# Offset starting values for the semaphores that pace the runtime-counted loops of the adjacency build and the layer-0 expert pass

A Trainium2 kernel in raw Bass, reviewed for correctness before it was run.

## The reference

~~~python
import numpy as np
import jax
import jax.numpy as jnp
def _softmax(x, axis=-1):
    return jax.nn.softmax(x, axis=axis)
def _gelu(x):
    return jax.nn.gelu(x, approximate=True)
def _silu(x):
    return jax.nn.silu(x)
def _sigmoid(x):
    return jax.nn.sigmoid(x)
def _layernorm(x, axis=-1, eps=1e-05):
    m = jnp.mean(x, axis=axis, keepdims=True)
    v = jnp.var(x, axis=axis, keepdims=True)
    return (x - m) / jnp.sqrt(v + eps)
def _scatter_add(tgt, idx, src, axis=0):
    return tgt.at[idx].add(src)
def _segment_sum(src, seg, n):
    return jax.ops.segment_sum(src, seg, n)
kernel_name = 'mk_gps_d2_gnn_r8_f01994'
def setup_inputs(seed: int=0):
    np.random.seed(seed)
    _w = jnp.asarray
    def _rec_inputs():
        import jax
        import jax.numpy as jnp
        _gk = jax.random.key(seed)
        x = -8.776e-05 + 1 * jax.random.normal(jax.random.fold_in(_gk, 1), (1250, 512), jnp.float32)
        src = jax.random.randint(jax.random.fold_in(_gk, 2), (20000,), 0, 1250, jnp.int32)
        dst = jax.random.randint(jax.random.fold_in(_gk, 3), (20000,), 0, 1250, jnp.int32)
        _o = jnp.argsort(dst, stable=True)
        src = src[_o]
        dst = dst[_o]
        return (x, src, dst)
    x, src, dst = _rec_inputs()
    def _L0_gnn_setup():
        import jax, jax.numpy as jnp
        import numpy as np
        N_NODES = 1250
        key = jax.random.key(seed)
        k1, k2, k3, k4, k5 = jax.random.split(key, 5)
        x = jax.random.normal(k1, (N_NODES, 512), dtype=jnp.float32)
        edge_index = jax.random.randint(k2, (2, 20000), 0, N_NODES, dtype=jnp.int64)
        W_l = jax.random.normal(k3, (512, 512), dtype=jnp.float32) * 0.04
        b_l = jax.random.normal(k4, (512,), dtype=jnp.float32) * 0.04
        W_r = jax.random.normal(k5, (512, 512), dtype=jnp.float32) * 0.04
        return {'x': x, 'edge_index': edge_index, 'W_l': W_l, 'b_l': b_l, 'W_r': W_r}
    _L0_gnn_all = _L0_gnn_setup()
    _L0_gnn_in = {k: v for k, v in _L0_gnn_all.items() if k in ('W_l', 'b_l', 'W_r')}
    del _L0_gnn_all
    def _L0_mix_setup():
        import jax, jax.numpy as jnp
        import numpy as np
        B, N, C = (8, 1024, 512)
        H = 8
        D = C // H
        EPS = 1e-06
        def _linear_attention(q, k, v):
            qf = jax.nn.elu(q) + 1.0
            kf = jax.nn.elu(k) + 1.0
            kv = jnp.einsum('bhnd,bhne->bhde', kf, v)
            z = jnp.einsum('bhnd,bhd->bhn', qf, kf.sum(axis=2))
            out = jnp.einsum('bhnd,bhde->bhne', qf, kv) / (z[..., None] + EPS)
            return out
        key = jax.random.key(seed)
        k1, k2, k3, k4 = jax.random.split(key, 4)
        x = jax.random.normal(k1, (B, N, C), dtype=jnp.float32)
        w_qkv = jax.random.normal(k2, (C, 3 * C), dtype=jnp.float32) * (1.0 / np.sqrt(C))
        w_proj = jax.random.normal(k3, (C, C), dtype=jnp.float32) * (1.0 / np.sqrt(C))
        b_proj = jax.random.normal(k4, (C,), dtype=jnp.float32) * 0.01
        return {'x': x, 'w_qkv': w_qkv, 'w_proj': w_proj, 'b_proj': b_proj}
    _L0_mix_all = _L0_mix_setup()
    _L0_mix_in = {k: v for k, v in _L0_mix_all.items() if k in ('w_qkv', 'w_proj', 'b_proj')}
    del _L0_mix_all
    def _L0_ffn_setup():
        import jax, jax.numpy as jnp
        import numpy as np
        B, S, D, E, H, TOP_K = (16, 512, 512, 8, 1024, 2)
        key = jax.random.key(seed)
        ks = jax.random.split(key, 6)
        x = jax.random.normal(ks[0], (B, S, D), jnp.float32)
        gate_w = jax.random.normal(ks[1], (D, E), jnp.float32) * 0.02
        gate_b = jnp.zeros((E,), jnp.float32)
        w1 = jax.random.normal(ks[2], (E, D, H), jnp.float32) * 0.02
        b1 = jnp.zeros((E, H), jnp.float32)
        w2 = jax.random.normal(ks[3], (E, H, D), jnp.float32) * 0.02
        b2 = jnp.zeros((E, D), jnp.float32)
        return {'x': x, 'gate_w': gate_w, 'gate_b': gate_b, 'w1': w1, 'b1': b1, 'w2': w2, 'b2': b2}
    _L0_ffn_all = _L0_ffn_setup()
    _L0_ffn_in = {k: v for k, v in _L0_ffn_all.items() if k in ('gate_w', 'gate_b', 'w1', 'b1', 'w2', 'b2')}
    del _L0_ffn_all
    def _L1_gnn_setup():
        import jax, jax.numpy as jnp
        import numpy as np
        def _gcn_conv(x, edge_index, W, b):
            N = x.shape[0]
            loops = jnp.arange(N, dtype=edge_index.dtype)
            src = jnp.concatenate([edge_index[0], loops])
            dst = jnp.concatenate([edge_index[1], loops])
            deg = jax.ops.segment_sum(jnp.ones_like(dst, dtype=x.dtype), dst, num_segments=N)
            dinv = jnp.where(deg > 0, jax.lax.rsqrt(deg), 0.0)
            norm = dinv[src] * dinv[dst]
            xw = x @ W
            msgs = norm[:, None] * xw[src]
            out = jax.ops.segment_sum(msgs, dst, num_segments=N)
            return out + b
        key = jax.random.key(seed)
        ks = jax.random.split(key, 8)
        N, E = (1250, 20000)
        IN, OUT, TC = (512, 512, 256)
        x = jax.random.normal(ks[0], (N, IN), dtype=jnp.float32)
        t_emb = jax.random.normal(ks[1], (TC,), dtype=jnp.float32)
        edge_index = jax.random.randint(ks[2], (2, E), 0, N, dtype=jnp.int64)
        W = jax.random.normal(ks[3], (IN, OUT), dtype=jnp.float32) / np.sqrt(IN)
        b = jnp.zeros((OUT,), dtype=jnp.float32)
        Wt = jax.random.normal(ks[4], (TC, OUT), dtype=jnp.float32) / np.sqrt(TC)
        bt = jnp.zeros((OUT,), dtype=jnp.float32)
        return {'x': x, 't_emb': t_emb, 'edge_index': edge_index, 'W': W, 'b': b, 'Wt': Wt, 'bt': bt}
    _L1_gnn_all = _L1_gnn_setup()
    _L1_gnn_in = {k: v for k, v in _L1_gnn_all.items() if k in ('t_emb', 'W', 'b', 'Wt', 'bt')}
    del _L1_gnn_all
    def _L1_mix_setup():
        import jax, jax.numpy as jnp
        import numpy as np
        key = jax.random.key(seed)
        k1, k2, k3 = jax.random.split(key, 3)
        B, S, E = (4, 512, 512)
        x = jax.random.normal(k1, (B, S, E), dtype=jnp.float32)
        lim_qkv = float(np.sqrt(6.0 / (E + 3 * E)))
        W_qkv = jax.random.uniform(k2, (3 * E, E), minval=-lim_qkv, maxval=lim_qkv, dtype=jnp.float32)
        b_qkv = jnp.zeros((3 * E,), dtype=jnp.float32)
        lim_out = float(np.sqrt(6.0 / (E + E)))
        W_out = jax.random.uniform(k3, (E, E), minval=-lim_out, maxval=lim_out, dtype=jnp.float32)
        b_out = jnp.zeros((E,), dtype=jnp.float32)
        return {'x': x, 'W_qkv': W_qkv, 'b_qkv': b_qkv, 'W_out': W_out, 'b_out': b_out}
    _L1_mix_all = _L1_mix_setup()
    _L1_mix_in = {k: v for k, v in _L1_mix_all.items() if k in ('W_qkv', 'b_qkv', 'W_out', 'b_out')}
    del _L1_mix_all
    def _L1_ffn_setup():
        import jax, jax.numpy as jnp
        import numpy as np
        B, S, D, E, O = (1024, 256, 512, 16, 512)
        key = jax.random.key(seed)
        k_x, k_wg, k_bg, k_we, k_be = jax.random.split(key, 5)
        scale_g = 1.0 / np.sqrt(D)
        scale_e = 1.0 / np.sqrt(D)
        return {'x': jax.random.normal(k_x, (B, S, D), dtype=jnp.float32), 'Wg': jax.random.uniform(k_wg, (D, E), jnp.float32, -scale_g, scale_g), 'bg': jax.random.uniform(k_bg, (E,), jnp.float32, -scale_g, scale_g), 'We': jax.random.uniform(k_we, (E, D, O), jnp.float32, -scale_e, scale_e), 'be': jax.random.uniform(k_be, (E, O), jnp.float32, -scale_e, scale_e)}
    _L1_ffn_all = _L1_ffn_setup()
    _L1_ffn_in = {k: v for k, v in _L1_ffn_all.items() if k in ('Wg', 'bg', 'We', 'be')}
    del _L1_ffn_all
    return {'x': x, 'src': src, 'dst': dst, 'L0_gnn_W_l': _L0_gnn_in['W_l'], 'L0_gnn_b_l': _L0_gnn_in['b_l'], 'L0_gnn_W_r': _L0_gnn_in['W_r'], 'L0_mix_w_qkv': _L0_mix_in['w_qkv'], 'L0_mix_w_proj': _L0_mix_in['w_proj'], 'L0_mix_b_proj': _L0_mix_in['b_proj'], 'L0_ffn_gate_w': _L0_ffn_in['gate_w'], 'L0_ffn_gate_b': _L0_ffn_in['gate_b'], 'L0_ffn_w1': _L0_ffn_in['w1'], 'L0_ffn_b1': _L0_ffn_in['b1'], 'L0_ffn_w2': _L0_ffn_in['w2'], 'L0_ffn_b2': _L0_ffn_in['b2'], 'L1_gnn_t_emb': _L1_gnn_in['t_emb'], 'L1_gnn_W': _L1_gnn_in['W'], 'L1_gnn_b': _L1_gnn_in['b'], 'L1_gnn_Wt': _L1_gnn_in['Wt'], 'L1_gnn_bt': _L1_gnn_in['bt'], 'L1_mix_W_qkv': _L1_mix_in['W_qkv'], 'L1_mix_b_qkv': _L1_mix_in['b_qkv'], 'L1_mix_W_out': _L1_mix_in['W_out'], 'L1_mix_b_out': _L1_mix_in['b_out'], 'L1_ffn_Wg': _L1_ffn_in['Wg'], 'L1_ffn_bg': _L1_ffn_in['bg'], 'L1_ffn_We': _L1_ffn_in['We'], 'L1_ffn_be': _L1_ffn_in['be']}
def reference(x, src, dst, L0_gnn_W_l, L0_gnn_b_l, L0_gnn_W_r, L0_mix_w_qkv, L0_mix_w_proj, L0_mix_b_proj, L0_ffn_gate_w, L0_ffn_gate_b, L0_ffn_w1, L0_ffn_b1, L0_ffn_w2, L0_ffn_b2, L1_gnn_t_emb, L1_gnn_W, L1_gnn_b, L1_gnn_Wt, L1_gnn_bt, L1_mix_W_qkv, L1_mix_b_qkv, L1_mix_W_out, L1_mix_b_out, L1_ffn_Wg, L1_ffn_bg, L1_ffn_We, L1_ffn_be):
    import jax
    import jax.numpy as jnp
    def _L0_gnn_ref(x, edge_index, W_l, b_l, W_r):
        import jax, jax.numpy as jnp
        import numpy as np
        N_NODES = 1250
        src, dst = (edge_index[0], edge_index[1])
        n = x.shape[0]
        summed = jax.ops.segment_sum(x[src], dst, num_segments=n)
        deg = jax.ops.segment_sum(jnp.ones_like(src, dtype=x.dtype), dst, num_segments=n)
        agg = summed / jnp.maximum(deg, 1.0)[:, None]
        out = agg @ W_l.T + b_l + x @ W_r.T
        out = jax.nn.relu(out)
        return out
    def _L0_mix_ref(x, w_qkv, w_proj, b_proj):
        import jax, jax.numpy as jnp
        import numpy as np
        B, N, C = (8, 1024, 512)
        H = 8
        D = C // H
        EPS = 1e-06
        def _linear_attention(q, k, v):
            qf = jax.nn.elu(q) + 1.0
            kf = jax.nn.elu(k) + 1.0
            kv = jnp.einsum('bhnd,bhne->bhde', kf, v)
            z = jnp.einsum('bhnd,bhd->bhn', qf, kf.sum(axis=2))
            out = jnp.einsum('bhnd,bhde->bhne', qf, kv) / (z[..., None] + EPS)
            return out
        b, n, c = x.shape
        qkv = x @ w_qkv
        qkv = qkv.reshape(b, n, 3, H, D).transpose(2, 0, 3, 1, 4)
        q, k, v = (qkv[0], qkv[1], qkv[2])
        attn = _linear_attention(q, k, v)
        y = attn.transpose(0, 2, 1, 3).reshape(b, n, c)
        return y @ w_proj + b_proj
    def _L0_ffn_ref(x, gate_w, gate_b, w1, b1, w2, b2):
        import jax, jax.numpy as jnp
        import numpy as np
        B, S, D, E, H, TOP_K = (16, 512, 512, 8, 1024, 2)
        orig_shape = x.shape
        xf = x.reshape(-1, orig_shape[-1])
        T = xf.shape[0]
        n_experts = gate_w.shape[-1]
        scores = jax.nn.softmax(xf @ gate_w + gate_b, axis=-1)
        top_w, top_i = jax.lax.top_k(scores, TOP_K)
        top_w = top_w / top_w.sum(axis=-1, keepdims=True)
        combine = jnp.zeros((T, n_experts), xf.dtype).at[jnp.arange(T)[:, None], top_i].add(top_w)
        out = jnp.zeros_like(xf)
        for e in range(n_experts):
            h = jax.nn.gelu(xf @ w1[e] + b1[e], approximate=False)
            out = out + combine[:, e:e + 1] * (h @ w2[e] + b2[e])
        return out.reshape(orig_shape)
    def _L1_gnn_ref(x, t_emb, edge_index, W, b, Wt, bt):
        import jax, jax.numpy as jnp
        import numpy as np
        def _gcn_conv(x, edge_index, W, b):
            N = x.shape[0]
            loops = jnp.arange(N, dtype=edge_index.dtype)
            src = jnp.concatenate([edge_index[0], loops])
            dst = jnp.concatenate([edge_index[1], loops])
            deg = jax.ops.segment_sum(jnp.ones_like(dst, dtype=x.dtype), dst, num_segments=N)
            dinv = jnp.where(deg > 0, jax.lax.rsqrt(deg), 0.0)
            norm = dinv[src] * dinv[dst]
            xw = x @ W
            msgs = norm[:, None] * xw[src]
            out = jax.ops.segment_sum(msgs, dst, num_segments=N)
            return out + b
        h = _gcn_conv(x, edge_index, W, b)
        time_emb = t_emb @ Wt + bt
        return h + time_emb
    def _L1_mix_ref(x, W_qkv, b_qkv, W_out, b_out):
        import jax, jax.numpy as jnp
        import numpy as np
        B, S, E = x.shape
        H = 8
        D = E // H
        qkv = x @ W_qkv.T + b_qkv
        qkv = qkv.reshape(B, S, H, 3 * D)
        q, k, v = jnp.split(qkv, 3, axis=-1)
        q = jax.nn.sigmoid(q)
        k = jax.nn.sigmoid(k)
        i = jnp.sum(q * jnp.sum(k, axis=1, keepdims=True), axis=3, keepdims=True)
        o = jnp.sum(k * jnp.sum(q, axis=1, keepdims=True), axis=3, keepdims=True)
        i_hat = jnp.sum(q * jnp.sum(k / o, axis=1, keepdims=True), axis=3, keepdims=True)
        o_hat = jnp.sum(k * jnp.sum(q / i, axis=1, keepdims=True), axis=3, keepdims=True)
        vw = v * jax.nn.softmax(o_hat, axis=1)
        kv = jnp.einsum('bshd,bshe->bsde', k, vw)
        r = jnp.einsum('bshd,bsde->bshe', q / i, kv) * jax.nn.sigmoid(i_hat)
        values = r.reshape(B, S, E)
        return values @ W_out.T + b_out
    def _L1_ffn_ref(x, Wg, bg, We, be):
        import jax, jax.numpy as jnp
        import numpy as np
        B, S, D, E, O = (1024, 256, 512, 16, 512)
        scores = jax.nn.softmax(jnp.mean(x, axis=1) @ Wg + bg, axis=-1)
        idx = jnp.argmax(scores, axis=-1)
        gate = jnp.take_along_axis(scores, idx[:, None], axis=-1)
        W_sel = We[idx]
        b_sel = be[idx]
        y = jnp.einsum('bsd,bdo->bso', x, W_sel) + b_sel[:, None, :]
        return gate[:, :, None] * y
    edge_index = jnp.stack([src, dst])
    xn = _layernorm(x, axis=-1)
    x = x + _L0_gnn_ref(xn, edge_index, L0_gnn_W_l, L0_gnn_b_l, L0_gnn_W_r) + _L0_mix_ref(xn[None], L0_mix_w_qkv, L0_mix_w_proj, L0_mix_b_proj)[0]
    x = x + _L0_ffn_ref(_layernorm(x, axis=-1)[None], L0_ffn_gate_w, L0_ffn_gate_b, L0_ffn_w1, L0_ffn_b1, L0_ffn_w2, L0_ffn_b2)[0]
    xn = _layernorm(x, axis=-1)
    x = x + _L1_gnn_ref(xn, L1_gnn_t_emb, edge_index, L1_gnn_W, L1_gnn_b, L1_gnn_Wt, L1_gnn_bt) + _L1_mix_ref(xn[None], L1_mix_W_qkv, L1_mix_b_qkv, L1_mix_W_out, L1_mix_b_out)[0]
    x = x + _L1_ffn_ref(_layernorm(x, axis=-1)[None], L1_ffn_Wg, L1_ffn_bg, L1_ffn_We, L1_ffn_be)[0]
    return x
_drawn_inputs = setup_inputs
def setup_inputs(seed=0):
    import zlib
    import numpy as np
    out = dict(_drawn_inputs(seed))
    spreads = {'L0_ffn_gate_b': (0.0, 0.1),
     'L0_ffn_b1': (0.0, 0.459),
     'L0_ffn_b2': (0.0, 0.1),
     'L1_gnn_b': (0.0, 0.1),
     'L1_gnn_bt': (0.0, 0.1),
     'L1_mix_b_qkv': (0.0, 2.0),
     'L1_mix_b_out': (0.0, 0.1)}
    factors = {'L0_mix_b_proj': 6.069,
     'L1_mix_W_qkv': 200.0,
     'L1_mix_W_out': 200.0,
     'L1_ffn_be': 34.892,
     'L1_ffn_bg': 8.0}
    for name, (base, spread) in spreads.items():
        noise = np.random.default_rng([zlib.crc32(name.encode()), seed]).standard_normal(out[name].shape)
        drawn = base * np.exp(spread * noise) if base else spread * noise
        out[name] = jnp.asarray(drawn.astype(out[name].dtype))
    for name, factor in factors.items():
        out[name] = (out[name] * factor).astype(out[name].dtype)
    return out
~~~

## The kernel before

This version passed the check below.

Parts that the change does not touch are left out, as marked.

~~~python
from contextlib import ExitStack
import numpy as np
import concourse.bass as bass
from concourse import mybir
ALU = mybir.AluOpType
ACT = mybir.ActivationFunctionType
AX = mybir.AxisListType
F32 = mybir.dt.float32
F16 = mybir.dt.float16
BF16 = mybir.dt.bfloat16
I32 = mybir.dt.int32
U32 = mybir.dt.uint32
N, D, EDGES = 1250, 512, 20000
P = 128
TP = 125
NT = N // TP
KB = D // P
CHUNKS = [(0, 500), (500, 500), (1000, 250)]
PAIRS = EDGES // (2 * TP)
H, HD = 8, 64
E0, F0, SLOT = 8, 1024, 128
FB = F0 // P
SLOTS = (2 * N - E0) // SLOT + E0 + 1
SLOTS_SURE = 2 * N // SLOT + 1
E1 = 16
EPS_LN, EPS_ATT = 1e-5, 1e-6
GROUP = 10
GW = GROUP * H
GROUPS = N // GROUP
BATCH = 5
BIG = 1000.0
HALF = NT // 2
# ... lines 33 to 39 left out
class Chain:
    def __init__(self, eng, count):
        self.eng, self.count = eng, count
    def __call__(self, ins):
        self.eng.wait_ge(self.count.sem, self.count.add(ins))
def blocks(w):
    return w.rearrange("(b p) n -> p b n", p=P)
def build(nc, t):
    with ExitStack() as top:
        def sb(name, shape, dt=F32, scope=top):
            return scope.enter_context(nc.sbuf_tensor(name, shape, dt))
        def sem(name):
            return top.enter_context(nc.semaphore(name))
        bank = top.enter_context(nc.psum_tensor("bank", [P, 8, 512], F32))
# ... lines 54 to 77 left out
        slots_x = nc.dram_tensor("slots_x", (SLOTS * SLOT, D), F32, kind="Internal").ap()
        slots_y = nc.dram_tensor("slots_y", (SLOTS * SLOT, D), F32, kind="Internal").ap()
# ... lines 80 to 85 left out
        def layernorm(block, which):
            base = which * NT
            @block.vector
            def _(dve):
                chain = Chain(dve, dve_n)
                for i in range(NT):
                    if which == 0:
                        dve.wait_ge(s_x[i // HALF], 16)
                    nc.vector.bn_stats(stats[:, i], x_res[:, i]).then_inc(s_bn, 1)
                    dve.wait_ge(s_bn, base + i + 1)
                    ins = nc.vector.bn_aggr(moments[:, i], stats[:, i])
                    if i % HALF == HALF - 1:
# ... lines 98 to 108 left out
            def _(pe):
                if which == 0:
                    pe.wait_ge(s_const, 16 * N_CONST)
                for i in range(NT):
                    pe.wait_ge(s_normed, base + i + 1)
                    if i >= 2:
                        pe.wait_ge(s_evac, base + i - 1)
                    for b in range(KB):
                        ins = nc.tensor.transpose(bank[:, i % 2, b * P:b * P + TP], xn_r[:, i, b * P:(b + 1) * P],
# ... lines 118 to 120 left out
            def _(act):
# ... lines 122 to 125 left out
                for i in range(NT):
                    act.wait_ge(s_turned, base + i + 1)
                    nc.scalar.copy(xn_c[:, :, i * TP:(i + 1) * TP],
                                   bank[:, i % 2, :].rearrange("p (b n) -> p b n", b=KB)[:, :, 0:TP]).then_inc(s_evac, 1)
        N_CONST = 7
# ... lines 131 to 135 left out
        with ExitStack() as scope:
# ... lines 137 to 149 left out
            s_hot = [sem("onehot_ready_0"), sem("onehot_ready_1")]
            s_used = [sem("onehot_used_0"), sem("onehot_used_1")]
            s_adj = sem("window_copied")
            s_plan, s_edge_f = sem("plan_ready"), sem("edges_as_floats")
            s_span = sem("span_ready")
            s_spanp = sem("span_turned")
            with nc.Block() as block:
# ... lines 157 to 159 left out
                                                    (headmask, t["c_headmask"]), (tokmask, t["c_tokmask"]),
                                                    (iota, t["c_iota"]), (smallc, t["c_small"])]):
                        sp.dma_start(dst[:], src).then_inc(s_const, 16)
                    for n, name in enumerate(("src", "dst")):
                        sp.dma_start(edge_i[:, n], t[name].rearrange("(u e) -> u e", e=2 * TP)).then_inc(s_edges, 16)
                    sp.dma_start(wqkv, blocks(t["L0_mix_w_qkv"])).then_inc(s_w0, 16)
                    for dst, name in ((w_l, "L0_gnn_W_l"), (w_r, "L0_gnn_W_r"), (w_proj, "L0_mix_w_proj")):
                        sp.dma_start(dst[:], blocks(t[name])).then_inc(s_w0, 16)
                    for dst, name in ((b_l, "L0_gnn_b_l"), (b_proj, "L0_mix_b_proj")):
                        sp.dma_start(dst[:], t[name].partition_broadcast(TP)).then_inc(s_w0, 16)
                    sp.wait_ge(s_zero, 1)
                    fill = slots_x[0:SLOTS * SLOT].rearrange("(p a) d -> p (a d)", p=P)
                    width = 4 * D
                    for c in range(SLOTS // 4):
                        sp.dma_start(fill[:, c * width:(c + 1) * width], zeros[:]).then_inc(s_zfill, 16)
                    spare = slots_y[SLOTS_SURE * SLOT:].rearrange("(p a) d -> p (a d)", p=P)
                    for c in range((SLOTS - SLOTS_SURE) // 4):
                        sp.dma_start(spare[:, c * width:(c + 1) * width], zeros[:]).then_inc(s_zfill, 16)
                    sp.wait_ge(s_zfill, 16 * ((2 * SLOTS - SLOTS_SURE) // 4))
                @block.scalar
                def _(act):
                    for c in range(2):
                        act.dma_start(x_res[:, c * HALF:(c + 1) * HALF],
                                      t["x"].rearrange("(t p) d -> p t d", p=TP)[:, c * HALF:(c + 1) * HALF]).then_inc(s_x[c], 16)
                @block.gpsimd
                def _(pool):
                    nc.gpsimd.memset(zeros[:], 0.0).then_inc(s_zero, 1)
            with nc.Block() as block:
                layernorm(block, 0)
            with nc.Block() as block:
                @block.vector
                def _(dve):
                    chain = Chain(dve, dve_n)
                    nc.vector.memset(zeros16[:], 0.0)
                    chain(nc.vector.memset(ones16[:], 1.0))
                    dve.wait_ge(s_edges, 32)
                    nc.vector.tensor_copy(edge_f[:], edge_i[:]).then_inc(s_edge_f, 1)
                    dve.wait_ge(s_edge_f, 1)
                    chain(nc.vector.tensor_reduce(span[:, 0:1], edge_f[:, 1], AX.X, ALU.min))
                    chain(nc.vector.tensor_reduce(span[:, 1:2], edge_f[:, 1], AX.X, ALU.max))
                    for m in range(2):
                        nc.vector.tensor_scalar(span_w[:, m], ones[0:PAIRS, 0:NT], span[:, m:m + 1], None,
                                                ALU.mult).then_inc(s_span, 1)
                    dve.wait_ge(s_spanp, 1)
                    spans = bank[0:NT, 1, :]
                    w_first, w_last = smallc[0:NT, 0:1], smallc[0:NT, 1:2]
                    pair_no = smallc[0:NT, 8:8 + PAIRS]
                    chain(nc.vector.tensor_scalar(fl1[:], spans[:, P:P + PAIRS], w_first, None, ALU.is_ge))
                    chain(nc.vector.scalar_tensor_tensor(fl2[:], spans[:, 0:PAIRS], w_last, fl1[:], ALU.is_le, ALU.mult))
                    chain(nc.vector.scalar_tensor_tensor(key[:], pair_no, -BIG, fl2[:], ALU.add, ALU.mult))
                    chain(nc.vector.tensor_reduce(plan[:, 0:1], key[:], AX.X, ALU.min))
                    chain(nc.vector.scalar_tensor_tensor(key[:], pair_no, 1.0, fl2[:], ALU.add, ALU.mult))
                    chain(nc.vector.tensor_reduce(plan[:, 1:2], key[:], AX.X, ALU.max))
                    chain(nc.vector.tensor_scalar(plan[:, 0:1], plan[:, 0:1], BIG, PAIRS - 1.0, ALU.add, ALU.min))
                    chain(nc.vector.tensor_tensor(plan[:, 2:3], plan[:, 1:2], plan[:, 0:1], ALU.subtract))
                    nc.vector.tensor_scalar(plan[:, 2:3], plan[:, 2:3], 1.0, None, ALU.max).then_inc(s_span, 1)
                    dve.wait_ge(s_spanp, 2)
                    chain(nc.vector.tensor_copy(plan[:, 3:4], bank[0:NT, 2, 0:1]))
                    for m in range(2):
                        chain(nc.vector.tensor_copy(edge_c[:, m, :, 0:PAIRS], bank[0:TP, 0, :].rearrange(
                            "p (m j u) -> p m j u", m=2, j=2)[:, m, :, 0:PAIRS]))
                    nc.vector.tensor_copy(plan_i[:], plan[:]).then_inc(s_plan, 1)
                    dve.wait_ge(s_plan, 1)
                    for w in range(NT):
                        first = dve.value_load(plan_i[w:w + 1, 0:1], min_val=0, max_val=PAIRS - 1)
                        count = dve.value_load(plan_i[w:w + 1, 2:3], min_val=1, max_val=PAIRS)
                        base = dve.value_load(plan_i[w:w + 1, 3:4], min_val=0, max_val=NT * PAIRS)
                        with dve.Fori(0, count) as i:
                            for j in range(2):
                                dve.wait_ge(s_used[j], base + i)
                                nc.vector.tensor_scalar(onehot_dst[:, j], iota[0:TP, w * TP:(w + 1) * TP],
                                                        edge_c[:, 1, j, bass.ds(first + i, 1)], None,
                                                        ALU.is_equal).then_inc(s_hot[j], 1)
                                nc.vector.tensor_scalar(onehot_src[:, j], iota[0:TP, :],
                                                        edge_c[:, 0, j, bass.ds(first + i, 1)], None,
                                                        ALU.is_equal).then_inc(s_hot[j], 1)
                @block.tensor
                def _(pe):
                    pe.wait_ge(s_edge_f, 1)
                    for m in range(2):
                        for j in range(2):
                            nc.tensor.transpose(bank[0:TP, 0, (2 * m + j) * P:(2 * m + j) * P + PAIRS],
                                                edge_f[:, m, j * TP:(j + 1) * TP], ident[0:PAIRS, 0:PAIRS])
                    pe.wait_ge(s_span, 2)
                    for m in range(2):
                        ins = nc.tensor.matmul(bank[0:NT, 1, m * P:m * P + PAIRS], span_w[:, m],
                                               ident[0:PAIRS, 0:PAIRS], start=True, stop=True)
                    ins.then_inc(s_spanp, 1)
                    pe.wait_ge(s_span, 3)
                    nc.tensor.matmul(bank[0:NT, 2, 0:1], before[0:NT, 0:NT], plan[:, 2:3],
                                     start=True, stop=True).then_inc(s_spanp, 1)
                    pe.wait_ge(s_plan, 1)
                    for w in range(NT):
                        count = pe.value_load(plan_i[w:w + 1, 2:3], min_val=1, max_val=PAIRS)
                        base = pe.value_load(plan_i[w:w + 1, 3:4], min_val=0, max_val=NT * PAIRS)
                        bk = 3 * (w % 2) if w else 3 * (w % 2)
                        if w >= 2:
                            pe.wait_ge(s_adj, w - 1)
                        for b in range(3):
                            nc.tensor.matmul(bank[0:TP, bk + b, :], zeros16[0:TP, 0:TP], zeros16[0:TP, :],
                                             start=True, stop=False, skip_group_check=True)
                        with pe.Fori(0, count) as i:
                            for j in range(2):
                                pe.wait_ge(s_hot[j], 2 * (base + i) + 2)
                                nc.tensor.matmul(bank[0:TP, bk + 2, 2 * P - 1:2 * P], onehot_dst[:, j], ones16[0:TP, 0:1],
                                                 start=False, stop=False, skip_group_check=True)
                                for s in range(NT):
                                    ins = nc.tensor.matmul(
                                        bank[0:TP, bk + s // 4, (s % 4) * P:(s % 4) * P + TP],
                                        onehot_src[:, j, s * TP:(s + 1) * TP], onehot_dst[:, j],
                                        start=False, stop=False, skip_group_check=True)
                                ins.then_inc(s_used[j], 1)
                @block.scalar
                def _(act):
                    act.wait_ge(s_plan, 1)
                    for w in range(NT):
                        count = act.value_load(plan_i[w:w + 1, 2:3], min_val=1, max_val=PAIRS)
                        base = act.value_load(plan_i[w:w + 1, 3:4], min_val=0, max_val=NT * PAIRS)
                        bk = 3 * (w % 2)
                        act.wait_ge(s_used[1], base + count)
                        win = bank[0:TP, bk:bk + 3, :].rearrange("p b (r n) -> p (b r) n", n=P)
                        nc.scalar.copy(adj_t[:, :, w * TP:(w + 1) * TP], win[:, 0:NT, 0:TP])
                        nc.scalar.copy(deg[:, w:w + 1], win[:, NT - 1, P - 1:P]).then_inc(s_adj, 1)
        with ExitStack() as scope:
            agg = wqkv0[:, 0:KB * N].rearrange("p (b n) -> p b n", b=KB)
            q_c = sb("q_c", [P, KB, N], scope=scope)
            qtmp = sb("qtmp", [P, 2, 512], scope=scope)
            kv_r = sb("kv_r", [TP, 2, 2 * D], scope=scope)
            ksum = sb("ksum", [P, KB], scope=scope)
            ksum_h = sb("ksum_h", [P, KB, P], scope=scope)
            kv_h = sb("kv_h", [P, KB, P], scope=scope)
            kvw = w_proj
            rdeg = sb("rdeg", [TP, NT], scope=scope)
            s_q, s_kv, s_min, s_exp, s_qf = (sem(n) for n in ("q_ready", "kv_ready", "min_ready", "exp_ready", "q_feature"))
            s_kf, s_vc, s_acc, s_agg, s_aggc, s_z, s_qz = (sem(n) for n in (
                "k_feature", "v_copied", "kv_summed", "agg_ready", "agg_copied", "z_ready", "q_scaled"))
            s_kvh, s_kvw, s_kvwc, s_out, s_outc = (sem(n) for n in ("kv_masked", "kvw_ready", "kvw_copied", "out_ready", "out_used"))
            s_bp = sem("bias_added")
            NQ = KB * len(CHUNKS)
            with nc.Block() as block:
                @block.gpsimd
                def _(pool):
                    pool.wait_ge(s_w0, 96)
                    for i in range(NT):
                        nc.gpsimd.tensor_tensor(x_res[:, i], x_res[:, i], b_proj[:], ALU.add).then_inc(s_bp, 1)
                @block.tensor
                def _(pe):
                    pe.wait_ge(s_w0, 96)
                    n = 0
                    for m in range(KB):
                        for a, w in CHUNKS:
                            if n >= 2:
                                pe.wait_ge(s_qf, n - 1)
                            for b in range(KB):
                                ins = nc.tensor.matmul(bank[:, n % 2, 0:w], wqkv[:, b, m * P:(m + 1) * P], xn_c[:, b, a:a + w],
                                                       start=b == 0, stop=b == KB - 1)
                            ins.then_inc(s_q, 1)
                            n += 1
                    def kv_sums(i):
                        pe.wait_ge(s_kf, i + 1)
                        pe.wait_ge(s_vc, i + 1)
                        k, v = kv_r[:, i % 2, 0:D], kv_r[:, i % 2, D:2 * D]
                        for m in range(KB):
                            nc.tensor.matmul(bank[:, 6, m * P:(m + 1) * P], v[:, m * P:(m + 1) * P], k[:, m * P:(m + 1) * P],
                                             start=i == 0 and m == 0, stop=i == NT - 1, skip_group_check=True)
                        for m in range(KB):
                            ins = nc.tensor.matmul(bank[:, 7, m:m + 1], k[:, m * P:(m + 1) * P], ones[0:TP, 0:1],
                                                   start=i == 0 and m == 0, stop=i == NT - 1, skip_group_check=True)
                        ins.then_inc(s_acc, 1)
                    for i in range(NT):
                        if i >= 2:
                            pe.wait_ge(s_kf, i - 1)
                            pe.wait_ge(s_vc, i - 1)
                        for g in range(2):
                            for b in range(KB):
                                ins = nc.tensor.matmul(bank[0:TP, 2 + 2 * (i % 2) + g, :], xn_c[:, b, i * TP:(i + 1) * TP],
                                                       wqkv[:, b, (1 + g) * D:(2 + g) * D], start=b == 0, stop=b == KB - 1)
                            ins.then_inc(s_kv, 1)
                        if i >= 1:
                            kv_sums(i - 1)
                    kv_sums(NT - 1)
                    n = 0
                    for m in range(KB):
                        for a, w in CHUNKS:
                            if n < 2:
                                pe.wait_ge(s_qf, NQ)
                            else:
                                pe.wait_ge(s_aggc, n - 1)
                            for s in range(NT):
# ... lines 349 to 453 left out
        with ExitStack() as moe:
# ... lines 455 to 462 left out
            s_w = [sem(f"expert_loaded_{e}") for e in range(E0)]
            s_hd, s_gelu, s_yd, s_ye, s_yst, s_xl, s_xt, s_xr = (sem(n) for n in (
                "hidden_ready", "gelu_ready", "y_ready", "y_added", "y_stored", "slot_loaded", "slot_turned", "slot_columns"))
            def load_expert(eng, e):
# ... lines 467 to 471 left out
            with ExitStack() as scope:
# ... lines 473 to 484 left out
                with nc.Block() as block:
# ... lines 486 to 504 left out
                    def _(dve):
                        chain = Chain(dve, dve_n)
                        V = nc.vector
# ... lines 508 to 524 left out
                            chain(V.tensor_reduce(best, probs, AX.X, ALU.max))
                            chain(V.tensor_tensor(ex[:], probs, over_e(best), ALU.is_equal))
                            chain(V.scalar_tensor_tensor(ky[:], ex[:], -float(E0), iota_e, ALU.mult, ALU.add))
                            chain(V.tensor_reduce(mx[:], ky[:], AX.X, ALU.min))
                            chain(V.tensor_tensor(hot, ky[:], over_e(mx[:]), ALU.is_equal))
                        pick(pr[:], r1[:], oh1[:])
                        chain(V.scalar_tensor_tensor(p2[:], oh1[:], -2.0, pr[:], ALU.mult, ALU.add))
                        pick(p2[:], r2[:], oh2[:])
                        V.tensor_tensor(m01[:], oh1[:], oh2[:], ALU.add).then_inc(s_oh, 1)
                        chain(V.tensor_tensor(sm[:], r1[:], r2[:], ALU.add))
                        chain(V.reciprocal(sm[:], sm[:]))
                        chain(V.tensor_tensor(choice[:, 0], r1[:], sm[:], ALU.mult))
                        chain(V.tensor_tensor(choice[:, 1], r2[:], sm[:], ALU.mult))
                        chain(V.memset(tot[:, 0], 0.0))
                        dve.wait_ge(s_pre, 1)
                        for i in range(NT):
                            chain(V.tensor_tensor(tot[:, i + 1], tot[:, i], bank[0:TP, 2, i * E0:(i + 1) * E0], ALU.add))
                        steps = smallc[0:TP, 144:144 + NT].unsqueeze(1).to_broadcast([TP, E0, NT])
                        chain(V.tensor_tensor(gt[:], tot[:, NT].unsqueeze(2).to_broadcast([TP, E0, NT]), steps, ALU.is_gt))
                        chain(V.tensor_reduce(tbl[:, 0, 0:E0], gt[:], AX.X, ALU.add))
                        chain(V.tensor_scalar(tbl[:, 0, 0:E0], tbl[:, 0, 0:E0], 1.0, None, ALU.max))
                        chain(V.memset(tbl[:, 1, 0:1], 0.0))
                        chain(V.memset(tbl[:, 0, E0:E0 + 1], 0.0))
                        for e in range(E0):
                            chain(V.tensor_tensor(tbl[:, 1, e + 1:e + 2], tbl[:, 1, e:e + 1], tbl[:, 0, e:e + 1], ALU.add))
                        chain(V.tensor_copy(table_i[:], tbl[0:1]))
                        pre = bank[0:TP, 1, 0:NT * E0].rearrange("p (t e) -> p t e", e=E0)
                        chain(V.tensor_tensor(rank[:], tot[:, 0:NT], pre, ALU.add))
                        chain(V.scalar_tensor_tensor(rank[:], over_t(tbl[:, 1, 0:E0]), float(SLOT), rank[:], ALU.mult, ALU.add))
                        for c, hot in enumerate((oh1, oh2)):
                            chain(V.tensor_tensor(ky[:], hot[:], rank[:], ALU.mult))
                            chain(V.tensor_reduce(place[:, c], ky[:], AX.X, ALU.add))
                        V.tensor_copy(place_i[:], place[:]).then_inc(s_pl, 1)
                    @block.scalar
                    def _(act):
                        act.wait_ge(s_oh, 1)
                        act_n.add(nc.scalar.activation(pr[:], pr[:], ACT.Exp))
                    @block.gpsimd
                    def _(pool):
                        pool.wait_ge(s_pl, 1)
                        for i in range(NT):
                            for c in range(2):
                                pool.indirect_dma_start(
                                    out=slots_x, out_offset=bass.IndirectOffsetOnAxis(ap=place_i[:, c, i:i + 1], axis=0),
                                    in_=xn_r[:, i], in_offset=None).then_inc(s_sc, 16)
                        pool.wait_ge(s_sc, 16 * 2 * NT)
            with ExitStack() as scope:
                s_free, s_stored = sem("expert_buffers_free"), sem("results_stored")
                slot_r = sb("slot_r", [P, D], scope=scope)
                slot_c = sb("slot_c", [P, KB, P], scope=scope)
                hid = sb("hid", [P, FB, P], scope=scope)
                y_sb = sb("y_sb", [P, D], scope=scope)
                hid_p = bank[:, 4:8, 0:P]
                turn_p = bank[:, 2, :].rearrange("p (b n) -> p b n", b=KB)
                y_p = bank[:, 3, :]
                def expert_slots(eng, e):
                    count = eng.value_load(table_i[0:1, 0, e:e + 1], min_val=1, max_val=NT)
                    base = eng.value_load(table_i[0:1, 1, e:e + 1], min_val=0, max_val=SLOTS - 1)
                    return count, base
                def slot_rows(dram, g):
                    if not isinstance(g, int):
                        g = nc.s_assert_within(g, 0, SLOTS - 1, skip_runtime_bounds_check_because=(
                            "the experts' slots number SLOTS - 1 at most, as their sizes sum to 2 N"))
                    return dram.rearrange("(s p) d -> s p d", p=SLOT)[bass.ds(g, 1)].rearrange("a p d -> (a p) d")
                with nc.Block() as block:
                    @block.gpsimd
                    def _(pool):
                        for e in range(2, E0):
                            count, base = expert_slots(pool, e - 2)
                            pool.wait_ge(s_ye, base + count)
                            pool.sem_inc(s_free, 1)
                            pool.wait_ge(s_free, e - 1)
                            load_expert(pool, e)
                    @block.sync
                    def _(sp):
                        sp.dma_start(slot_r[:], slot_rows(slots_x, 0)).then_inc(s_xl, 16)
                        for e in range(E0):
                            count, base = expert_slots(sp, e)
                            with sp.Fori(0, count) as i:
                                g = base + i
                                sp.wait_ge(s_xt, g + 1)
                                sp.dma_start(slot_r[:], slot_rows(slots_x, g + 1)).then_inc(s_xl, 16)
                                sp.wait_ge(s_ye, g + 1)
                                sp.dma_start(slot_rows(slots_y, g), y_sb[:]).then_inc(s_yst, 16)
                        total = sp.value_load(table_i[0:1, 1, E0:E0 + 1], min_val=E0, max_val=SLOTS - 1)
                        sp.wait_ge(s_yst, 16 * total)
                        sp.sem_inc(s_stored, 1)
                        sp.wait_ge(s_stored, 1)
                    @block.tensor
                    def _(pe):
                        def turn(g):
                            pe.wait_ge(s_xl, 16 * (g + 1))
                            for b in range(KB):
                                ins = nc.tensor.transpose(turn_p[:, b], slot_r[:, b * P:(b + 1) * P], ident[:])
                            ins.then_inc(s_xt, 1)
                        turn(0)
                        for e in range(E0):
                            q = e % 2
                            pe.wait_ge(s_w[e], 64)
                            count, base = expert_slots(pe, e)
                            with pe.Fori(0, count) as i:
                                g = base + i
                                pe.wait_ge(s_xr, g + 1)
                                for f in range(FB):
                                    if f >= 4:
                                        pe.wait_ge(s_gelu, g * FB + f - 3)
                                    for b in range(KB):
                                        ins = nc.tensor.matmul(hid_p[:, f % 4], w1_sb[:, q, b, f * P:(f + 1) * P], slot_c[:, b],
                                                               start=b == 0, stop=b == KB - 1)
                                    ins.then_inc(s_hd, 1)
                                turn(g + 1)
                                pe.wait_ge(s_ye, g)
                                for f in range(FB):
                                    pe.wait_ge(s_gelu, g * FB + f + 1)
                                    ins = nc.tensor.matmul(y_p, hid[:, f], w2_sb[:, q, f], start=f == 0, stop=f == FB - 1)
                                ins.then_inc(s_yd, 1)
                    @block.scalar
                    def _(act):
                        for e in range(E0):
                            q = e % 2
                            act.wait_ge(s_w[e], 64)
                            count, base = expert_slots(act, e)
                            with act.Fori(0, count) as i:
                                g = base + i
                                act.wait_ge(s_yd, g)
                                for f in range(FB):
                                    act.wait_ge(s_hd, g * FB + f + 1)
                                    nc.scalar.activation(hid[:, f], hid_p[:, f % 4], ACT.Gelu,
                                                         bias=b1_sb[:, q, f:f + 1]).then_inc(s_gelu, 1)
                    @block.vector
                    def _(dve):
                        dve.wait_ge(s_xt, 1)
                        nc.vector.tensor_copy(slot_c[:], turn_p).then_inc(s_xr, 1)
                        for e in range(E0):
                            q = e % 2
                            dve.wait_ge(s_w[e], 64)
                            count, base = expert_slots(dve, e)
                            with dve.Fori(0, count) as i:
                                g = base + i
                                dve.wait_ge(s_xt, g + 2)
                                nc.vector.tensor_copy(slot_c[:], turn_p).then_inc(s_xr, 1)
                                dve.wait_ge(s_yd, g + 1)
                                dve.wait_ge(s_yst, 16 * g)
                                nc.vector.tensor_tensor(y_sb[:], y_p, b2_sb[:, q], ALU.add).then_inc(s_ye, 1)
            with ExitStack() as scope:
                got = sb("got", [TP, 4, D], scope=scope)
                s_got = [sem(f"gathered_{q}") for q in range(4)]
                s_mix = sem("gathered_used")
                with nc.Block() as block:
                    @block.gpsimd
                    def _(pool):
                        for n in range(2 * NT):
                            i, c = n // 2, n % 2
                            if n >= 4:
                                pool.wait_ge(s_mix, n - 3)
                            pool.indirect_dma_start(
                                out=got[:, n % 4], out_offset=None, in_=slots_y,
                                in_offset=bass.IndirectOffsetOnAxis(ap=place_i[:, c, i:i + 1], axis=0)).then_inc(s_got[n % 4], 16)
                    @block.vector
                    def _(dve):
                        for n in range(2 * NT):
                            i, c = n // 2, n % 2
                            dve.wait_ge(s_got[n % 4], 16 * (n // 4 + 1))
                            nc.vector.scalar_tensor_tensor(x_res[:, i], got[:, n % 4], choice[:, c, i:i + 1], x_res[:, i],
                                                           ALU.mult, ALU.add).then_inc(s_mix, 1)
                            dve.wait_ge(s_mix, n + 1)
        with ExitStack() as layer1:
            qi = sb("qi", [P, H * N], scope=layer1)
            qi_h = qi[:].rearrange("p (h n) -> p h n", h=H)
            wqkv1 = qi[:, 0:KB * 3 * D].rearrange("p (b n) -> p b n", b=KB)
            w_out = sb("w_out", [P, KB, D], scope=layer1)
            bias_c = sb("bias_c", [P, H + KB], scope=layer1)
            s_w1l, s_wg = sem("layer1_mix_weights"), sem("layer1_gnn_weights")
            with ExitStack() as scope:
                w_g = sb("w_g", [P, KB, D], scope=scope)
                w_t = sb("w_t", [P, 2, D], scope=scope)
                t_emb = sb("t_emb", [P, 2], scope=scope)
                t_rep = sb("t_rep", [P, 2, TP], scope=scope)
                bias3 = sb("bias3", [TP, 3, D], scope=scope)
                bias_r = sb("bias_r", [TP, D], scope=scope)
                dinv = sb("dinv", [TP, NT], scope=scope)
                xw = sb("xw", [TP, NT, D], scope=scope)
                utmp = bias3
                s_dinv, s_te, s_xw, s_xwc, s_hop, s_hopc, s_trep, s_b3 = (sem(n) for n in (
                    "dinv_ready", "time_ready", "xw_ready", "xw_copied", "hop_ready", "hop_used", "time_repeated", "bias_summed"))
                with nc.Block() as block:
                    layernorm(block, 2)
                    @block.sync
                    def _(sp):
                        sp.dma_start(w_g[:], blocks(t["L1_gnn_W"])).then_inc(s_wg, 16)
                        sp.dma_start(w_t[:], blocks(t["L1_gnn_Wt"])).then_inc(s_wg, 16)
                        sp.dma_start(t_emb[:], t["L1_gnn_t_emb"]).then_inc(s_wg, 16)
                        for c, name in enumerate(("L1_gnn_b", "L1_gnn_bt", "L1_mix_b_out")):
                            sp.dma_start(bias3[:, c], t[name].partition_broadcast(TP)).then_inc(s_wg, 16)
                        sp.dma_start(wqkv1, blocks(t["L1_mix_W_qkv"])).then_inc(s_w1l, 16)
                        sp.dma_start(w_out[:], blocks(t["L1_mix_W_out"])).then_inc(s_w1l, 16)
                        sp.dma_start(bias_c[:], t["L1_mix_b_qkv"]).then_inc(s_w1l, 16)
                with nc.Block() as block:
                    @block.tensor
                    def _(pe):
                        pe.wait_ge(s_wg, 96)
                        for i in range(NT):
                            if i >= 2:
                                pe.wait_ge(s_xwc, i - 1)
                            for b in range(KB):
                                ins = nc.tensor.matmul(bank[0:TP, i % 2, :], xn_c[:, b, i * TP:(i + 1) * TP], w_g[:, b],
                                                       start=b == 0, stop=b == KB - 1)
                            ins.then_inc(s_xw, 1)
                        pe.wait_ge(s_trep, 1)
                        for b in range(2):
                            ins = nc.tensor.matmul(bank[0:TP, 2, :], t_rep[:, b], w_t[:, b], start=b == 0, stop=b == 1)
                        ins.then_inc(s_te, 1)
# ... lines 737 to 776 left out
            with ExitStack() as scope:
# ... lines 778 to 802 left out
                with nc.Block() as block:
# ... lines 804 to 864 left out
                    def _(dve):
                        chain = Chain(dve, dve_n)
                        V = nc.vector
# ... lines 868 to 904 left out
                with nc.Block() as block:
                    NB = GROUPS // BATCH
# ... lines 907 to 971 left out
            with ExitStack() as scope:
# ... lines 973 to 990 left out
                with nc.Block() as block:
# ... lines 992 to 1021 left out
                    def _(dve):
                        chain = Chain(dve, dve_n)
                        V = nc.vector
# ... lines 1025 to 1066 left out
def kernel(**inputs):
# ... lines 1068 to 1081 left out
    for name, v in a.items():
        v = np.ascontiguousarray(v)
        arrays["in_" + name] = v
        t[name] = nc.dram_tensor("in_" + name, v.shape, mybir.dt.from_np(v.dtype), kind="ExternalInput").ap()
    t["out"] = nc.dram_tensor("out_x", (N, D), F32, kind="ExternalOutput").ap()
# ... lines 1087 to 1090 left out
~~~

## The change

Several waits inside loops with runtime trip counts had a target of zero on their first trip, because the buffer they guard starts out free. The change gives each such semaphore one opening credit from the engine that owns it: `s_used[0]`, `s_used[1]` and `s_yd` from the tensor engine, `s_ye` from the vector engine, and `s_yst` (16, one store's worth) from the sync engine. Every wait on these semaphores is raised by the same amount. The pacing of one-hot buffers, hidden blocks, `y_p` and `y_sb` stays as it was, with every wait now naming a real increment.

~~~diff
--- before.py
+++ after.py
@@ -225,17 +225,19 @@
                         count = dve.value_load(plan_i[w:w + 1, 2:3], min_val=1, max_val=PAIRS)
                         base = dve.value_load(plan_i[w:w + 1, 3:4], min_val=0, max_val=NT * PAIRS)
                         with dve.Fori(0, count) as i:
                             for j in range(2):
-                                dve.wait_ge(s_used[j], base + i)
+                                dve.wait_ge(s_used[j], base + i + 1)
                                 nc.vector.tensor_scalar(onehot_dst[:, j], iota[0:TP, w * TP:(w + 1) * TP],
                                                         edge_c[:, 1, j, bass.ds(first + i, 1)], None,
                                                         ALU.is_equal).then_inc(s_hot[j], 1)
                                 nc.vector.tensor_scalar(onehot_src[:, j], iota[0:TP, :],
                                                         edge_c[:, 0, j, bass.ds(first + i, 1)], None,
                                                         ALU.is_equal).then_inc(s_hot[j], 1)
                 @block.tensor
                 def _(pe):
+                    for j in range(2):
+                        pe.sem_inc(s_used[j], 1)
                     pe.wait_ge(s_edge_f, 1)
                     for m in range(2):
                         for j in range(2):
                             nc.tensor.transpose(bank[0:TP, 0, (2 * m + j) * P:(2 * m + j) * P + PAIRS],
@@ -275,9 +277,9 @@
                     for w in range(NT):
                         count = act.value_load(plan_i[w:w + 1, 2:3], min_val=1, max_val=PAIRS)
                         base = act.value_load(plan_i[w:w + 1, 3:4], min_val=0, max_val=NT * PAIRS)
                         bk = 3 * (w % 2)
-                        act.wait_ge(s_used[1], base + count)
+                        act.wait_ge(s_used[1], base + count + 1)
                         win = bank[0:TP, bk:bk + 3, :].rearrange("p b (r n) -> p (b r) n", n=P)
                         nc.scalar.copy(adj_t[:, :, w * TP:(w + 1) * TP], win[:, 0:NT, 0:TP])
                         nc.scalar.copy(deg[:, w:w + 1], win[:, NT - 1, P - 1:P]).then_inc(s_adj, 1)
         with ExitStack() as scope:
@@ -590,25 +592,26 @@
                     @block.gpsimd
                     def _(pool):
                         for e in range(2, E0):
                             count, base = expert_slots(pool, e - 2)
-                            pool.wait_ge(s_ye, base + count)
+                            pool.wait_ge(s_ye, base + count + 1)
                             pool.sem_inc(s_free, 1)
                             pool.wait_ge(s_free, e - 1)
                             load_expert(pool, e)
                     @block.sync
                     def _(sp):
+                        sp.sem_inc(s_yst, 16)
                         sp.dma_start(slot_r[:], slot_rows(slots_x, 0)).then_inc(s_xl, 16)
                         for e in range(E0):
                             count, base = expert_slots(sp, e)
                             with sp.Fori(0, count) as i:
                                 g = base + i
                                 sp.wait_ge(s_xt, g + 1)
                                 sp.dma_start(slot_r[:], slot_rows(slots_x, g + 1)).then_inc(s_xl, 16)
-                                sp.wait_ge(s_ye, g + 1)
+                                sp.wait_ge(s_ye, g + 2)
                                 sp.dma_start(slot_rows(slots_y, g), y_sb[:]).then_inc(s_yst, 16)
                         total = sp.value_load(table_i[0:1, 1, E0:E0 + 1], min_val=E0, max_val=SLOTS - 1)
-                        sp.wait_ge(s_yst, 16 * total)
+                        sp.wait_ge(s_yst, 16 * total + 16)
                         sp.sem_inc(s_stored, 1)
                         sp.wait_ge(s_stored, 1)
                     @block.tensor
                     def _(pe):
@@ -616,8 +619,9 @@
                             pe.wait_ge(s_xl, 16 * (g + 1))
                             for b in range(KB):
                                 ins = nc.tensor.transpose(turn_p[:, b], slot_r[:, b * P:(b + 1) * P], ident[:])
                             ins.then_inc(s_xt, 1)
+                        pe.sem_inc(s_yd, 1)
                         turn(0)
                         for e in range(E0):
                             q = e % 2
                             pe.wait_ge(s_w[e], 64)
@@ -632,9 +636,9 @@
                                         ins = nc.tensor.matmul(hid_p[:, f % 4], w1_sb[:, q, b, f * P:(f + 1) * P], slot_c[:, b],
                                                                start=b == 0, stop=b == KB - 1)
                                     ins.then_inc(s_hd, 1)
                                 turn(g + 1)
-                                pe.wait_ge(s_ye, g)
+                                pe.wait_ge(s_ye, g + 1)
                                 for f in range(FB):
                                     pe.wait_ge(s_gelu, g * FB + f + 1)
                                     ins = nc.tensor.matmul(y_p, hid[:, f], w2_sb[:, q, f], start=f == 0, stop=f == FB - 1)
                                 ins.then_inc(s_yd, 1)
@@ -645,15 +649,16 @@
                             act.wait_ge(s_w[e], 64)
                             count, base = expert_slots(act, e)
                             with act.Fori(0, count) as i:
                                 g = base + i
-                                act.wait_ge(s_yd, g)
+                                act.wait_ge(s_yd, g + 1)
                                 for f in range(FB):
                                     act.wait_ge(s_hd, g * FB + f + 1)
                                     nc.scalar.activation(hid[:, f], hid_p[:, f % 4], ACT.Gelu,
                                                          bias=b1_sb[:, q, f:f + 1]).then_inc(s_gelu, 1)
                     @block.vector
                     def _(dve):
+                        dve.sem_inc(s_ye, 1)
                         dve.wait_ge(s_xt, 1)
                         nc.vector.tensor_copy(slot_c[:], turn_p).then_inc(s_xr, 1)
                         for e in range(E0):
                             q = e % 2
@@ -662,10 +667,10 @@
                             with dve.Fori(0, count) as i:
                                 g = base + i
                                 dve.wait_ge(s_xt, g + 2)
                                 nc.vector.tensor_copy(slot_c[:], turn_p).then_inc(s_xr, 1)
-                                dve.wait_ge(s_yd, g + 1)
-                                dve.wait_ge(s_yst, 16 * g)
+                                dve.wait_ge(s_yd, g + 2)
+                                dve.wait_ge(s_yst, 16 * g + 16)
                                 nc.vector.tensor_tensor(y_sb[:], y_p, b2_sb[:, q], ALU.add).then_inc(s_ye, 1)
             with ExitStack() as scope:
                 got = sb("got", [TP, 4, D], scope=scope)
                 s_got = [sem(f"gathered_{q}") for q in range(4)]
~~~

## The check

The check is the build for the chip, then a run in the instruction-level simulator with its race detector on. The run must end, and the outputs must be finite and agree with the reference within bounds. The ways it can end:

A. it passes
B. a data race: two accesses to the same memory (SBUF, PSUM or DRAM) that nothing orders, a PSUM bank conflict among them
C. a semaphore race: a wait that different increments can meet, or an increment or clear that is not ordered with a wait and can change what the wait sees
D. deadlock or hang: instructions wait on each other for ever, whether the build finds the cycle, the simulator stops, or the run times out
E. NaN or inf turns up in an output or on the way
F. wrong values: finite, but they differ from the reference by more than the check allows
G. a read of memory that was never written or still holds another tile's data, or an access out of bounds
H. the build refuses the kernel: no space, an operand or instruction that the hardware rules do not allow, or a check of the builder such as low-precision accumulation
I. the chip stops the program with an error

## The review, before the run

The change moves only semaphore values. The risks are a waiter left unshifted, a credit that arrives too late or twice, and a credit not ordered with the semaphore's ordinary increments.

**`s_used[j]`.** The tensor engine adds 1 before its first wait, then 1 per trip through `ins.then_inc(s_used[j], 1)`.
- The vector engine waits for `base + i + 1`. At window 0, trip 0 this is 1, met by the credit. At trip 1 it is 2, so trip 0's matmuls have finished reading before the one-hots are overwritten.
- `base` sums earlier windows' counts, so the first trip of a later window still waits for the last trip of the one before.
- The scalar engine waits for `base + count + 1`, which is the credit plus all second-half trips through this window. An unshifted wait would have copied the window one trip early, but this one is shifted.
- The first ordinary increment needs `s_hot[j]`, which the vector engine raises only after its wait for 1. The credit alone can meet that wait.

**`s_yd`.** The value is 1 after the credit and g + 2 after slot g's output matmul.
- The scalar engine waits for `g + 1`, so slot g-1 is finished before `hid` is overwritten.
- The vector engine waits for `g + 2`, so slot g is finished.
- These are the only two waiters.

**`s_ye`.** The vector engine adds 1 at block start, and slot g's add brings it to g + 2. There are three waiters.
- The tensor engine waits for `g + 1`, so `y_p` of slot g-1 has been consumed.
- The sync engine waits for `g + 2`, so `y_sb` of slot g is written.
- The pool engine waits for `base + count + 1`, so every slot of expert e-2 is added before its weights are overwritten.

**`s_yst`.** The sync engine adds 16, then each store adds 16.
- At g = 0 the vector engine waits for 16, the credit. At g = 1 it waits for 32, so store 0 has landed before `y_sb` is rewritten.
- Store 0 cannot supply the first 16. It is issued after `s_ye` reaches 2, and that add follows the vector engine's wait.
- The final wait is `16 * total + 16`. With 20 slots it is 336, which is 16 + 20·16.

**Deadlock.** Each credit comes first in its engine's block, apart from the tensor engine's `s_yd` credit, which precedes `turn(0)` and any wait. None depends on another engine inside the block. The added waits form no cycle, and the steady-state dependences are identical to the old ones.

**Ordering of increments.** For `s_used`, `s_yd` and `s_ye`, the credit and later increments come from one engine in program order. The later ones complete only after their instructions are dispatched behind the credit. For `s_yst`, the sync engine executes the credit before issuing any store. Successive stores are chained by the vector engine's wait, its add and `s_ye`. No two sources compete for one threshold. The pool engine's wait can be overtaken by later adds, but all those increments come from one engine, and this was already so.

**Registers and ranges.** The new targets are affine in loop values already in use, such as `2 * (base + i) + 2` and `g + 1`. The store wait stays below 16·28 + 16. The pool and sync engines already used `sem_inc` in this kernel.

**Memory and numerics.** No operand, bank, tile, shape or dtype changes. No read moves ahead of its producer, and the arithmetic is identical.

**Least trusted place:** `sp.sem_inc(s_yst, 16)`. The Trainium skill's "DMA: Bandwidth & Descriptors" page advises dedicating a semaphore to DMA and having it at 0 at first DMA use. Here it holds 16 and has a second kind of incrementer. The counts stay multiples of 16 and are fully ordered, so only a strict rule in the builder or detector would object. Nothing in the visible code shows such a rule.

Chances: A 84%, B 2%, C 6%, D 2%, E 0.5%, F 1%, G 0.5%, H 3%, I 1%.

Forecast: A.

## The result

The version passed the check.

## Which parts matter

Each of these was run through the same check:

- the change without its part at lines 607 to 620 (from `sp.wait_ge(s_ye, g + 1)`) of the kernel before: read memory that it had not written, or went out of bounds ("RuntimeError: Attempt to read data for sbuf tensor y_sb (id: 80) accessed memory that's potentially conflicting with /   - kv_r (line 50, ")
- the change without its part at lines 636 to 649 (from `pe.wait_ge(s_ye, g)`) of the kernel before: passed the check
- the change without its part at lines 656 to 667 (from `dve.wait_ge(s_xt, 1)`) of the kernel before: read memory that it had not written, or went out of bounds ("RuntimeError: Attempt to read data for psum tensor bank (id: 1) accessed memory that's partially uninitialized")

## Why

The change holds because each credited semaphore has every visible waiter raised by the same amount. The runs with parts left out show what happens to some of these waits without the raise.

**`s_ye` and `y_sb`.** `dve.sem_inc(s_ye, 1)` makes the value g + 2 after slot g's add. The store waits for `sp.wait_ge(s_ye, g + 2)`. One run left out that shift, the `s_yst` total shift and `pe.sem_inc(s_yd, 1)`.
- On trip 0 the store's wait for 1 is then met by the credit alone.
- The scalar engine's `act.wait_ge(s_yd, g + 1)` needs 1 and gets nothing, so no gelu, no output matmul and no add can happen.
- The store therefore reads a `y_sb` that nobody has written. The tool names exactly that: "Attempt to read data for sbuf tensor y_sb", on bytes conflicting with `kv_r`. A hang would have followed, but the read came first.

**`s_yd` and `y_p`.** Slot g's output matmul brings `s_yd` to g + 2, and the vector engine waits for that. Another run left out that shift, the `s_yst` shift beside it and the `s_ye` credit.
- On trip 0 the wait for 1 is met by the `s_yd` credit.
- The tensor engine's `pe.wait_ge(s_ye, g + 1)` then has only the add itself to satisfy it. The read of `y_p` is therefore certain to precede the first output matmul.
- The tool reports `bank` as "partially uninitialized". This fits the visible earlier writes to bank 3, which cover 125 of 128 partitions. Lines left out could also write there.

**Two shifts that are not load-bearing.** Without the shifts of `pe.wait_ge(s_ye, g)` and `act.wait_ge(s_yd, g)` the kernel still passed. Both waits are then one slot too weak, but other chains cover them.
- `y_p`: the load of slot g + 1 is issued in the sync engine's trip g, after trip g - 1 waited for `s_ye` at g + 1. `turn(g + 1)` waits for that load with `pe.wait_ge(s_xl, 16 * (g + 1))`, called with g + 1. The tensor engine's output matmul of slot g is therefore already behind the add of slot g - 1.
- `hid`: the scalar engine waits for `s_hd` at `g * FB + f + 1`. The matmul that raises it follows slot g - 1's output matmul on the tensor engine. The Trainium skill's "TensorE: Matmul & The Clock Gate" page states that matmuls start and end in program order.

**`s_yst`.** Store g is issued after the add of slot g, which follows `dve.wait_ge(s_yst, 16 * g + 16)`. At most one store is in flight, so the counts are exact. Dropping the `s_yst` credit by itself is not run. By the code, the vector engine's first wait for 16 would then never be met.

**`s_used`.** The scalar engine's `base + count + 1` counts the credit plus every second-half trip so far. Left unshifted, it would copy a window while the last trip's matmuls could still be writing it (not run). Without the credits there would be a cycle (not run). In code order the vector block comes first, waiting on `s_used[j]`, which the tensor block raises. The tensor block follows, waiting on `s_hot[j]`, which the vector block raises.

**The pool wait.** Unshifted, `base + count` is met before the last slot of expert e - 2 is added, so its weights could be overwritten while in use (not run).

The evidence does not test the `s_used` part, the pool shift or the `s_yst` credit singly. Each of the three runs removed several lines together.

## On a chip

The simulator accepted `s_yst` standing at 16 when its first store is issued, whereas the Trainium skill's "DMA: Bandwidth & Descriptors" page says a DMA semaphore must be 0 at first DMA use. Nothing shown runs this on a chip, so whether the offset is harmless there stays open.

## The review in hindsight

The forecast was right. The deciding step was writing down each semaphore's value after its credit and checking every waiter against it, including the easily missed ones: the pool engine's `base + count + 1`, the scalar engine's window copy and the final `16 * total + 16`. The line "Store 0 cannot supply the first 16" also closed the place where an engine's credit and DMA completions might have met.

The line "The tensor engine waits for `g + 1`, so `y_p` of slot g-1 has been consumed" and the one on the scalar engine's wait on `s_yd` are right: each wait is enough. The review did not ask whether they were needed. The run without both shifts passed, because `s_xl` through `turn(g + 1)` and `s_hd` in tensor program order already order them. Following those chains would have shown that these two shifts are redundant.

There is one small gap: the review pointed out that pool and sync already used `sem_inc`. The change adds it on the tensor and vector engines, for which the visible code gave no precedent. The pass settles that the build and simulator accept it.

## What to carry to other kernels

When a semaphore gains a starting credit, list every waiter on every engine and raise each by the same amount. A waiter left behind can be met on the first trip by the credit alone, and two runs here then read memory not yet written. A wait that can be weakened without failure is not proof that its neighbours can: look for the second chain that covers it. Check a credit on a DMA semaphore separately against the "DMA: Bandwidth & Descriptors" page's statement that such a semaphore must be 0 at first DMA use; the check accepted this kernel's `s_yst`, raised by sync-engine stores, standing at 16.
